# A change to a kernel

A Trainium2 kernel in raw Bass. Each change is traced through the code before it is run; then its result is given, and at the end why.

## The inputs

The reference program's inputs, by name, type and shape:

~~~text
x: float32 [100000, 128]
src: int32 [25000]
dst: int32 [25000]
edge_attr_3: float32 [25000, 3]
L0_gnn_W1: float32 [128, 128]
L0_gnn_att1: float32 [256]
L0_gnn_b1: float32 [128]
L0_gnn_W2: float32 [128, 128]
L0_gnn_att2: float32 [256]
L0_gnn_b2: float32 [128]
L0_gnn_prelu_a: float32 []
L1_gnn_W1: float32 [131, 128]
L1_gnn_b1: float32 [128]
L1_gnn_W2: float32 [128, 128]
L1_gnn_b2: float32 [128]
L1_gnn_gamma: float32 [128]
L1_gnn_beta: float32 [128]
~~~

## The kernel

This version passes the check below. Parts that the changes do not touch are left out, as marked.

~~~python
import concourse.bass as bass
import concourse.mybir as mybir
from contextlib import ExitStack
F32 = mybir.dt.float32
F16 = mybir.dt.float16
I32 = mybir.dt.int32
ALU = mybir.AluOpType
ACT = mybir.ActivationFunctionType
AX = mybir.AxisListType
P = 128
N = 100000
D = 128
E = 25000
T = 196
# ... lines 15 to 19 left out
LOW_BITS = 15
LOW = 2 ** LOW_BITS - 1
WIDE = 256
MERGED = 512
HALF = P // 2
ABSENT = EP
ROWS = EP + P
W = 132
EPS = 1e-5
LAST = P - 1
LEFT = E - LAST * T
HUGE = 1.0e38
PARTS = 2
PT = T // PARTS
DVE_END, POOL_END = 20, 50
G = 7
C = T // G
# ... lines 37 to 43 stand in the diff
    def __init__(self, n=0):
        self.n, self.base, self.start = n, 0, 0
    def next(self, by=1):
        self.n += by
        return self.base + self.n
    def loop(self, turn, each):
        self.start = self.base + self.n
        self.base, self.n = turn * each + self.start, 0
    def end(self, turns, each):
        assert self.n == each, (self.n, each)
        self.base, self.n = self.start + turns * each, 0
class Finished(Tally):
    def __init__(self, eng, sem, n=0):
        Tally.__init__(self, n)
        self.eng, self.sem = eng, sem
    def after(self, ins):
        ins.then_inc(self.sem, 1)
        self.eng.wait_ge(self.sem, self.next())
def over_chunks(eng, body, tallies=()):
    turns = C // 2 - 1
    with eng.Fori(0, turns, 1) as i:
        for tally, each in tallies:
            tally.loop(i, 2 * each)
        body(i * 2, 0, False)
        body(i * 2 + 1, 1, False)
    for tally, each in tallies:
        tally.end(turns, 2 * each)
    body(C - 2, 0, False)
    body(C - 1, 1, True)
def turns(eng, n, depth, body, tallies=(), unrolled=0):
    warm = depth + depth % 2
    def live(c):
        return [0 <= c - k < n for k in range(depth + 1)]
# ... lines 77 to 89 stand in the diff
    if not isinstance(value, int) or value > 0:
        eng.wait_ge(sem, value)
def squares(nc, fin, rows, less_mean, unused, total):
    for g, place in enumerate(unused):
        ins = nc.scalar.activation(place, rows[:, g, :], ACT.Square, bias=less_mean[:, g:g + 1],
                                   accum_out=total[:, g:g + 1])
    fin.after(ins)
def semaphore(nc, ctx, name):
    handle = nc.alloc_semaphore(name)
    ctx.callback(nc.clear_and_free_semaphores, [handle])
    return handle
def phase(nc):
    ctx = ExitStack()
    ctx.callback(nc.all_engine_barrier, sem_only=True)
    return ctx
def row(ap):
    return ap.rearrange("p a n -> p (a n)")
def program(nc, x, src, dst, edge_attr, w1, att1, b1, w2, att2, b2, prelu_a,
            m1, mb1, m2, mb2, gamma, beta, out):
    ctx = ExitStack()
    with ctx:
        def sb(name, shape, dt=F32):
            return ctx.enter_context(nc.sbuf_tensor(name, shape, dt))
        def dram(name, shape, dt=F32):
            return nc.dram_tensor(name, shape, dt, kind="Internal").ap()
        big = sb("big", [P, T + 1, W])
# ... lines 116 to 122 left out
        before = sb("before", [P, P])
# ... lines 124 to 133 left out
        rows_ = {n: sb("row_" + n, [P, D]) for n in ("b1", "b2", "mb2", "gamma", "beta", "wi1", "wj1", "wi2", "wj2")}
# ... lines 135 to 141 left out
        orders = {}
        for o in ("d", "s"):
            orders[o] = {n: sb(f"{o}_{n}", [P, T]) for n in
                         ("prev", "new", "same", "next", "runs", "tail", "fix", "start")}
            orders[o].update({n: sb(f"{o}_{n}", [P, P]) for n in ("from_before", "from_later", "sel_before", "sel_later")})
            orders[o].update({n: sb(f"{o}_{n}", [P, 1]) for n in ("has_new",)})
            orders[o]["extra"] = sb(f"{o}_extra", [P, W])
# ... lines 149 to 153 left out
        ai, aj, top, ex, coef = (sb(n, [P, T]) for n in ("ai", "aj", "top", "ex", "coef"))
# ... lines 155 to 171 left out
        B = dict(locals())
# ... lines 173 to 179 left out
def shifted_loads(eng, dest, source, sem):
    eng.dma_start(dest[0:1, 1:T], source[0:T - 1].rearrange("(p t) -> p t", p=1)).then_inc(sem, 16)
    eng.dma_start(dest[1:LAST, :], source[T - 1:LAST * T - 1].rearrange("(p t) -> p t", t=T)).then_inc(sem, 16)
    eng.dma_start(dest[LAST:P, 0:LEFT + 1], source[LAST * T - 1:E].rearrange("(p t) -> p t", p=1)).then_inc(sem, 16)
# ... lines 184 to 194 left out
class RowSort:
    def __init__(self, nc, ctx, B, name, banks, signs, work, ready, home, aside):
        self.nc, self.B, self.aside = nc, B, aside
        self.banks, self.signs, self.work, self.ready, self.home = banks, signs, work, ready, home
        self.shown, self.turned, self.homeward, self.back = (
            semaphore(nc, ctx, f"{name}_{n}") for n in ("shown", "turned", "homeward", "back"))
    def vector(self, dve, fin, source):
        v, at = self.nc.vector, 0
        fin.after(v.tensor_scalar(self.work[0][:, :], source, self.signs[:, 0:1], None, ALU.mult))
        for level in range(1, 9):
# ... lines 205 to 208 left out
            at = 1 - at
            distance = size // 4
            while distance >= 1:
                fin.after(exchange(v, *pairs_at(self.work[at][:, :], distance), *pairs_at(self.work[1 - at][:, :], distance)))
                at, distance = 1 - at, distance // 2
        for level in range(9, 16):
# ... lines 215 to 220 left out
            while distance > 1:
                fin.after(exchange(v, *taken, *pairs_at(self.work[at][:, :], distance)))
                taken, at, distance = pairs_at(self.work[at][:, :], distance // 2), 1 - at, distance // 2
# ... lines 224 to 227 left out
            while distance > 1:
                fin.after(exchange(v, *taken, *pairs_at(self.work[at][:, :], distance)))
                taken, at, distance = pairs_at(self.work[at][:, :], distance // 2), 1 - at, distance // 2
# ... lines 231 to 243 left out
class Carry:
    def __init__(self, nc, ctx, B, name, bank):
        self.nc, self.B, self.bank = nc, B, bank
        self.last_up, self.row_up, self.most_up, self.col_up = (
            semaphore(nc, ctx, f"{name}_{n}") for n in ("last", "row", "most", "col"))
# ... lines 249 to 263 left out
class Flags:
    def __init__(self, nc, ctx, B, o, diag):
        self.nc, self.B, self.o = nc, B, o
        self.own, self.cols_up, self.rows_up, self.sent, self.came = (
            semaphore(nc, ctx, f"{o}_f_{n}") for n in ("own", "cols", "rows", "sent", "came"))
        self.diag_f, self.diag_l = diag[:, 0:P], diag[:, P:2 * P]
        self.ones_t, self.spare, self.heads = B["top"], B["ex"], B["coef"]
    def vector(self, dve):
        nc, B, o = self.nc, self.B, self.o
        q, ps = B["orders"][o], B["ps"]
        key = B["dst_key"] if o == "d" else B["s_key"]
        first, last = key[:, 0:1], key[:, T - 1:T]
        fin = Finished(dve, self.own)
# ... lines 277 to 295 left out
        fin.after(nc.vector.scalar_tensor_tensor(out=self.heads[:, :], in0=key[:, :], scalar=-float(PAD_KEY),
                                                 in1=q["new"][:, :], op0=ALU.add, op1=ALU.mult))
        fin.after(nc.vector.tensor_scalar(target[:, :], self.heads[:, :], float(PAD_KEY), None, ALU.add))
    def tensor(self, pe):
        nc, B, ps = self.nc, self.B, self.B["ps"]
# ... lines 301 to 303 left out
        pe.wait_ge(self.own, 4)
        propagate_pe(pe, nc, B, self.o, self.spare, self.sent, self.came, 1)
class Weights:
    def __init__(self, nc, ctx, B, space, zeros):
        self.nc, self.B = nc, B
        self.att_bc = [space[0][:, n * P:n * P + P] for n in range(4)]
        self.wt = [space[1][:, n * P:n * P + P] for n in range(2)]
        self.junk, self.unused = (space[1][:, n * P:n * P + P] for n in (2, 3))
# ... lines 312 to 314 left out
        self.up, self.turned, self.copied, self.spread, self.rows_up, self.absent_row, self.stored = (
            semaphore(nc, ctx, "w_" + n) for n in ("up", "turned", "copied", "spread", "rows_up", "absent_row", "stored"))
    def load(self, sp):
        B = self.B
# ... lines 319 to 328 left out
    def store(self, sp):
        B = self.B
        sp.wait_ge(self.absent_row, 2)
        sp.dma_start(B["hidden"][EP:ROWS, :], self.hid_row[:, :]).then_inc(self.stored, 16)
        sp.dma_start(B["hidden_aj"][EP:ROWS, :], B["aj_absent"][:, :]).then_inc(self.stored, 16)
        sp.dma_start(B["mixed"][EP:ROWS, :], self.zero_row).then_inc(self.stored, 16)
        sp.dma_start(B["mixed_m"][EP:ROWS, :], self.zero_row).then_inc(self.stored, 16)
        sp.wait_ge(self.stored, 64)
    def vector(self, dve, fin):
        nc, B, rows_, ps = self.nc, self.B, self.B["rows_"], self.B["ps"]
# ... lines 339 to 350 left out
        fin.after(nc.vector.tensor_scalar(self.junk, rows_["beta"][:, :], 1.0 / D, 0.0, ALU.mult, ALU.add,
                                          accum_out=B["beta_mean"][:, :]))
        fin.after(nc.vector.tensor_scalar(self.junk, rows_["b1"][:, :], -1.0, 0.0, ALU.mult, ALU.max))
        fin.after(nc.vector.scalar_tensor_tensor(out=self.hid_row[:, 0:D], in0=self.junk, scalar=B["drop"][:, 0:1],
                                                 in1=rows_["b1"][:, :], op0=ALU.mult, op1=ALU.add))
# ... lines 356 to 358 left out
        nc.vector.scalar_tensor_tensor(
            out=self.unused, in0=self.hid_row[:, 0:D], scalar=1.0, in1=rows_["wi2"][:, :],
            op0=ALU.mult, op1=ALU.mult, accum_out=self.hid_row[:, D:D + 1]).then_inc(self.absent_row, 2)
    def tensor(self, pe):
        nc, B, ps = self.nc, self.B, self.B["ps"]
# ... lines 364 to 372 left out
def shifted_loads(eng, dest, source, sem):
    eng.dma_start(dest[0:1, 1:T], source[0:T - 1].rearrange("(p t) -> p t", p=1)).then_inc(sem, 16)
    eng.dma_start(dest[1:LAST, :], source[T - 1:LAST * T - 1].rearrange("(p t) -> p t", t=T)).then_inc(sem, 16)
    eng.dma_start(dest[LAST:P, 0:LEFT + 1], source[LAST * T - 1:E].rearrange("(p t) -> p t", p=1)).then_inc(sem, 16)
def loads(eng, dest, source, first, t, sem):
    rows, left = E // t, E % t
    eng.dma_start(dest[first:first + rows, :], source[0:rows * t].rearrange("(p t) -> p t", t=t)).then_inc(sem, 16)
    eng.dma_start(dest[first + rows:first + rows + 1, 0:left], source[rows * t:E].rearrange("(p t) -> p t", p=1))\
       .then_inc(sem, 16)
def indices(nc, B):
    with phase(nc) as ctx:
        def sb(name, shape, dt=F32):
            return ctx.enter_context(nc.sbuf_tensor(name, shape, dt))
        def sem(name):
            return semaphore(nc, ctx, "i_" + name)
# ... lines 388 to 405 left out
        filled, own, made, pool_own = (sem(n) for n in ("filled", "own", "made", "pool_own"))
# ... lines 407 to 412 left out
        big_in = [sem(f"big{n}") for n in range(4)]
# ... lines 414 to 501 left out
        def quarter(ap):
            return ap.rearrange("p (h n) -> p h n", n=P)
        @block.vector
        def _(dve):
# ... lines 506 to 555 left out
            first = quarter(fs[3][:, :])[:, :, 0:HALF]
# ... lines 557 to 561 left out
            at = 0
            for step in range(1, 16):
# ... lines 564 to 568 left out
                at = 1 - at
# ... lines 570 to 598 left out
            at = 1 - at
            for step in range(15, 0, -1):
                distance = HALF >> step if step < 7 else MERGED >> (step - 6)
                given = (sbuf_pairs(v, fin, ps[6], distance, fs[2][:, 0:WIDE]) if step == 6
                         else pairs_at(merge[at][:, :], distance))
                last = unswapped(step, *given, *pairs_at(merge[1 - at][:, :], distance))
                at = 1 - at
# ... lines 606 to 610 left out
            low, high = quarter(merge[at][:, :])[:, :, 0:HALF], quarter(merge[at][:, :])[:, :, HALF:P]
            to = quarter(merge[1 - at][:, :])[:, :, HALF:P][:, :, ::-1]
# ... lines 613 to 635 left out
            fin.after(v.tensor_copy(B["orders"]["d"]["prev"][:, :], prev_i[:, :]))
            fin.after(v.memset(B["orders"]["d"]["prev"][0:1, 0:1], -1.0))
# ... lines 638 to 662 left out
            pe.wait_ge(r_home, 1)
            for h in range(4):
                ins = t.transpose(ps[7][0:HALF, h * P:h * P + P], merge[0][:, h * P + HALF:h * P + P], ident[:, :])
            ins.then_inc(r_back, 1)
            src_carry.tensor(pe, scan_w, WIDE)
            by_edge.tensor(pe)
            weights.tensor(pe)
            d_flags.tensor(pe)
            s_flags.tensor(pe)
def gather_dst(nc, B):
    big, ai, aj, rows_ = B["big"], B["ai"], B["aj"], B["rows_"]
    with phase(nc) as ctx:
        def sem(n):
            return semaphore(nc, ctx, "gd_" + n)
        ring = ctx.enter_context(nc.sbuf_tensor("gd_ring", [P, RING, D], F32))
        junk = [B["tmp_all"][:, g * D:g * D + D] for g in range(G - 1)] + [B["top"][:, 0:D]]
# ... lines 679 to 699 stand in the diff
            for t in range(T):
# ... lines 701 to 707 stand in the diff
                                      in_offset=bass.IndirectOffsetOnAxis(ap=B["dst_gather"][:, t:t + 1], axis=0))\
# ... lines 709 to 726 stand in the diff
            bare.scalar(act)
        @block.tensor
        def _(pe):
            bare.tensor(pe)
        @block.sync
        def _(sp):
            for q in range(C):
                for g in range(G):
                    sp.wait_ge(ring_in[(q % 2) * G + g], 16 * (q // 2) + 16)
                sp.dma_start(table[:, q * G:q * G + G, :], ring[:, (q % 4) * G:(q % 4) * G + G, :])\
                  .then_inc(ring_out[q % 4], 16)
            for n in range(4):
                sp.wait_ge(ring_out[n], 16 * (C // 4))
            sp.wait_ge(packed, 1)
            sp.dma_start(B["record"].rearrange("(p t) c -> p t c", t=T), rec[:, :, :]).then_inc(stored, 16)
            sp.wait_ge(stored, 16)
def propagate(dve, nc, B, o, fin, values, out, spare, sent, came, turn):
    q = B["orders"][o]
# ... lines 745 to 748 left out
    fin.after(nc.vector.scalar_tensor_tensor(out=out[:, :], in0=q["runs"][:, :], scalar=B["ps"][turn][:, 0:1],
                                             in1=out[:, :], op0=ALU.mult, op1=ALU.add))
def propagate_pe(pe, nc, B, o, spare, sent, came, turn):
    pe.wait_ge(sent, turn)
    nc.tensor.matmul(B["ps"][turn][:, 0:1], B["orders"][o]["from_before"][:, :], spare[:, 0:1],
                     start=True, stop=True).then_inc(came, 1)
def edge_logits(dve, nc, B, fin, ai, aj, out, spare):
    fin.after(nc.vector.tensor_tensor(spare, ai, aj, ALU.add))
    fin.after(nc.vector.scalar_tensor_tensor(out=out, in0=spare, scalar=0.2, in1=spare, op0=ALU.mult, op1=ALU.max))
def running_sums(nc, B, o, scale, name, more=None):
    q, big = B["orders"][o], B["big"]
    dve_end, pool_end = (DVE_END, POOL_END) if more is None else (22, 22)
    with phase(nc) as ctx:
        def sem(n):
            return semaphore(nc, ctx, name + n)
        own, act_scaled, pool_scaled, summed, extra_up = (
            sem(n) for n in ("own", "act_scaled", "pool_scaled", "summed", "extra"))
        extra = more(ctx) if more is not None else None
        mask = ctx.enter_context(nc.sbuf_tensor(name + "mask", [P, PARTS, PT + 1], F32))
        block = ctx.enter_context(nc.Block())
        def scale_rows(v, part, first, last):
            a, b = part * PT + first, part * PT + last
            factor = scale[:, a:b].rearrange("p (t a) -> p t a", a=1).to_broadcast([P, b - a, D])
            return v.tensor_tensor(big[:, a:b, 0:D], big[:, a:b, 0:D], factor, ALU.mult)
        if scale is not None:
            @block.scalar
            def _(act):
                for part in reversed(range(PARTS)):
                    with act.Fori(0, (PT - pool_end) // 4, 1) as i:
                        for j in range(4):
                            at = bass.ds(i * 4 + part * PT + pool_end + j, 1)
                            nc.scalar.activation(row(big[:, at, 0:D]), row(big[:, at, 0:D]), ACT.Copy, scale=scale[:, at])\
                                .then_inc(act_scaled, 1)
            @block.gpsimd
            def _(gp):
                if extra is None:
                    for part in reversed(range(PARTS)):
                        scale_rows(nc.gpsimd, part, DVE_END, POOL_END).then_inc(pool_scaled, 1)
                if extra is not None:
                    extra.gather(gp)
        @block.vector
        def _(dve):
            fin = Finished(dve, own)
            nc.vector.memset(mask[:, :, PT], 0.0)
            fin.after(nc.vector.tensor_copy(mask[:, :, 0:PT], q["next"][:, :].rearrange("p (k t) -> p k t", t=PT)))
            for n, part in enumerate(reversed(range(PARTS))):
                if scale is not None:
                    fin.after(scale_rows(nc.vector, part, 0, dve_end))
                    dve.wait_ge(act_scaled, (n + 1) * (PT - pool_end))
                    if extra is None:
# ... lines 799 to 812 left out
def conv_rows(nc, B):
    big, aj = B["big"], B["aj"]
    with phase(nc) as ctx:
        def sem(n):
            return semaphore(nc, ctx, "e1_" + n)
        rows_in = [sem(f"rows{n}") for n in range(4)]
        aj_in = [sem(f"aj{n}") for n in range(4)]
        bare = BareRows(nc, ctx, B, "c1")
# ... lines 821 to 848 left out
def conv_edges(nc, B, layer):
    q, big, ps = B["orders"]["d"], B["big"], B["ps"]
    ai, aj, top, ex, tmp = B["ai"], B["aj"], B["top"], B["ex"], B["tmp"]
    if layer == 1:
        conv_rows(nc, B)
    with phase(nc) as ctx:
        def sem(n):
            return semaphore(nc, ctx, f"m{layer}_" + n)
        own, cols_up, rows_up, shifted, exp_up = (sem(n) for n in ("own", "cols", "rows", "shifted", "exp"))
# ... lines 858 to 908 left out
    with phase(nc) as ctx:
        fixed, stored = (semaphore(nc, ctx, n) for n in (f"w{layer}_fixed", f"w{layer}_stored"))
# ... lines 911 to 917 left out
        def _(dve):
            with dve.Fori(0, T // 14, 1) as i:
                for j in range(14):
                    t = i * 14 + j
                    nc.vector.scalar_tensor_tensor(
                        out=row(big[:, bass.ds(t, 1), 0:130]), in0=q["extra"][:, 0:130], scalar=q["fix"][:, bass.ds(t, 1)],
                        in1=row(big[:, bass.ds(t, 1), 0:130]), op0=ALU.mult, op1=ALU.add).then_inc(fixed, 1)
# ... lines 925 to 929 left out
        def _(sp):
            store_sums(sp, B, layer, stored, fixed)
            sp.wait_ge(stored, 16 * 7)
class Records:
    def __init__(self, nc, ctx, B, share):
        self.nc, self.B = nc, B
        self.first, self.n = sum(SHARES[:share]), SHARES[share]
        self.inn = [semaphore(nc, ctx, f"rec{share}_in{k}") for k in range(4)]
# ... lines 938 to 946 left out
    def arrived(self, eng):
        for k in range(4):
            eng.wait_ge(self.inn[k], 16 * len(range(k, self.n, 4)))
def store_sums(sp, B, layer, stored, fixed):
    table = B["sums"][layer].rearrange("(p t) d -> p t d", t=T)
    part = T // 7
    for c in range(7):
        sp.wait_ge(fixed, part * (c + 1))
        sp.dma_start(table[:, part * c:part * c + part, :], B["big"][:, part * c:part * c + part, :]).then_inc(stored, 16)
def conv_nodes(nc, B, layer):
    q, big, ps, tmp = B["orders"]["s"], B["big"], B["ps"], B["tmp"]
    ai, coef, top, ex = B["ai"], B["coef"], B["top"], B["ex"]
    with phase(nc) as ctx:
        def sem(n):
            return semaphore(nc, ctx, f"n{layer}_" + n)
        big_in = [sem(f"big{n}") for n in range(4)]
        bare = BareRows(nc, ctx, B, f"n{layer}")
# ... lines 964 to 986 left out
    with phase(nc) as ctx:
        def sem(n):
            return semaphore(nc, ctx, f"a{layer}_" + n)
        own, shifted, exp_up, sent, came = (sem(n) for n in ("own", "shifted", "exp", "sent", "came"))
        block = ctx.enter_context(nc.Block())
        @block.vector
        def _(dve):
# ... lines 994 to 997 left out
            nc.vector.tensor_tensor(tmp[1][:, :], ex[:, :], big[:, 0:T, 130], ALU.subtract).then_inc(shifted, 1)
# ... lines 999 to 1025 left out
def first_rows(nc, B):
    ps, rows_ = B["ps"], B["rows_"]
    with phase(nc) as ctx:
        def sem(n):
            return semaphore(nc, ctx, "h_" + n)
        def sb(n, shape):
            return ctx.enter_context(nc.sbuf_tensor("h_" + n, shape, F32))
        own, fixed, turned, copied, product, biased, active, dotted = (
            sem(n) for n in ("own", "fixed", "turned", "copied", "product", "biased", "active", "dotted"))
        stored = [sem(f"stored{n}") for n in range(2)]
# ... lines 1036 to 1042 left out
        junk = sb("junk", [P, 2 * G, D])
# ... lines 1044 to 1046 left out
        def _(dve):
# ... lines 1048 to 1050 left out
            def body(c, pair, slot, live):
                newest, second, third = live
                other = 1 - slot
                if newest:
                    wait(dve, turned, c - 1)
# ... lines 1056 to 1058 left out
                if third:
                    dve.wait_ge(active, c - 1)
                    dve.wait_ge(biased, c - 1)
                    wait(dve, stored[slot], (pair - 1) * 16)
                    wait(dve, kept, c - 2)
# ... lines 1064 to 1066 left out
                    for g in range(G):
                        at = bass.ds(c * G + (g - 2 * G), 1)
# ... lines 1069 to 1074 left out
                    ins.then_inc(dotted, 1)
                    dve.wait_ge(dotted, c - 1)
                    nc.vector.tensor_copy(B["ai2_s"][:, bass.ds(c * G - 2 * G, G)], hid[slot][:, :, D]).then_inc(kept, 1)
# ... lines 1078 to 1088 left out
        def _(pe):
            def body(c, pair, slot, live):
                if not live[0]:
                    return
                pe.wait_ge(fixed, c + 1)
                for g, o in enumerate(bank_rows(ps, 2 * slot)):
                    ins = nc.tensor.transpose(o, full[slot][:, g, 0:D], B["ident"][:, :])
                ins.then_inc(turned, 1)
                pe.wait_ge(copied, c + 1)
                wait(pe, biased, c - 1)
                for g, o in enumerate(bank_rows(ps, 4 + 2 * slot)):
                    ins = nc.tensor.matmul(o, flipped[slot][:, g * D:g * D + D], B["w1s"][:, :], start=True, stop=True)
                ins.then_inc(product, 1)
            turns(pe, C, 2, body)
        @block.scalar
        def _(act):
            def body(c, pair, slot, live):
                other = 1 - slot
                if live[0]:
                    act.wait_ge(turned, c + 1)
                    wait(act, product, c - 1)
                    nc.scalar.activation(flipped[slot][:, 0:4 * D], ps[2 * slot][:, 0:4 * D], ACT.Copy)
                    nc.scalar.activation(flipped[slot][:, 4 * D:G * D], ps[2 * slot + 1][:, 0:3 * D], ACT.Copy)\
                        .then_inc(copied, 1)
                if live[1]:
                    act.wait_ge(biased, c)
                    nc.scalar.activation(below[other][:, :, :], pre[other][:, :, :], ACT.Relu, scale=-1.0)\
                        .then_inc(active, 1)
            turns(act, C, 2, body)
        @block.sync
        def _(sp):
            table = B["hidden"][0:EP, :].rearrange("(p t) c -> p t c", t=T)
            def body(c, slot, last):
                sp.wait_ge(dotted, c + 1)
                sp.dma_start(table[:, bass.ds(c * G, G), :], hid[slot][:, :, :]).then_inc(stored[slot], 16)
# ... lines 1124 to 1126 left out
            for n in range(2):
                sp.wait_ge(stored[n], 16 * (C // 2))
def wide(ap, g):
    return ap.rearrange("p (a d) -> p a d", a=1).to_broadcast([ap.shape[0], g, D])
class BareRows:
    def __init__(self, nc, ctx, B, name, beside=None):
        self.nc, self.B, self.n, self.beside = nc, B, BARE_CHUNKS[name], beside
        order = list(BARE_CHUNKS)
        assert sum(BARE_CHUNKS.values()) == DC and self.n % 2 == 0
        self.first = sum(BARE_CHUNKS[k] for k in order[:order.index(name)])
        def sem(n):
            return semaphore(nc, ctx, f"z{name}_" + n)
        def sb(n, shape):
            return ctx.enter_context(nc.sbuf_tensor(f"z{name}_" + n, shape, F32))
        self.own, self.act_own, self.x_free, self.below_up, self.clipped, self.mean_up, self.var_up = (
            sem(n) for n in ("own", "act_own", "x_free", "below_up", "clipped", "mean_up", "var_up"))
        self.roots_up, self.roots_turned, self.roots_row, self.factor_up, self.u_up, self.u_var_up, self.done, self.spread_up = (
            sem(n) for n in ("roots_up", "roots_turned", "roots_row", "factor_up", "u_up", "u_var_up", "done", "spread_up"))
        self.x_in, self.stored = ([sem(f"{n}{k}") for k in range(2)] for n in ("x_in", "stored"))
        self.x, self.v, self.result = ([sb(f"{n}{k}", [DP, DG, D]) for k in range(2)] for n in ("x", "v", "result"))
        self.below = sb("below", [DP, DG, D])
        self.factor, self.unused = ([B["ps"][first + g // 4][0:DP, (g % 4) * D:(g % 4) * D + D] for g in range(DG)]
                                    for first in (0, 3))
        self.mean = [sb(f"mean{k}", [DP, DG]) for k in range(2)]
        self.sum, self.squares, self.u_sum, self.u_mean, self.u_squares, self.u_dev, self.u_inv = (
            sb(n, [DP, DG]) for n in ("sum", "squares", "u_sum", "u_mean", "u_squares", "u_dev", "u_inv"))
        self.dev, self.inv = sb("dev", [DP, 2, DG]), sb("inv", [DP, 4, 32])
        self.spread, self.inv_row = sb("spread", [P, DG, D]), sb("inv_row", [P, DP])
    def vector(self, dve):
        v, B = self.nc.vector, self.B
        fin = Finished(dve, self.own)
        b2, beta = B["rows_"]["b2"][0:DP, :], B["rows_"]["beta"][0:DP, :]
        v.memset(self.inv[:, :, :], 0.0)
        v.memset(self.spread[64:P, :, :], 0.0)
        for g in range(DG):
            v.tensor_scalar(self.spread[0:32, g, :], B["ones"][0:32, :], B["ident"][0:32, g:g + 1], None, ALU.mult)
            ins = v.tensor_scalar(self.spread[32:64, g, :], B["rows_"]["gamma"][32:64, :], B["ident"][32:64, 32 + g:33 + g],
                                  None, ALU.mult)
        ins.then_inc(self.spread_up, 1)
        dve.wait_ge(self.spread_up, 1)
# ... lines 1167 to 1174 stand in the diff
            if middle:
                dve.wait_ge(self.var_up, c - 1)
                v.reciprocal(self.inv[:, 0:2, 0:DG], self.dev[:, :, :]).then_inc(self.roots_up, 1)
            if new:
                dve.wait_ge(self.clipped, c)
                dve.wait_ge(self.x_free, c)
                for g in range(DG):
                    ins = v.scalar_tensor_tensor(out=self.v[other][:, g, :], in0=self.below[:, g, :],
                                                 scalar=B["drop"][0:DP, 0:1], in1=self.v[other][:, g, :],
                                                 op0=ALU.mult, op1=ALU.add, accum_out=self.sum[:, g:g + 1])
# ... lines 1185 to 1190 stand in the diff
            if old:
                dve.wait_ge(self.u_var_up, c - 2)
                fin.after(v.reciprocal(self.u_inv[:, :], self.u_dev[:, :]))
                result = self.result[other]
                for g in range(DG):
                    ins = v.tensor_scalar(result[:, g, :], result[:, g, :], self.u_mean[:, g:g + 1],
                                          self.u_inv[:, g:g + 1], ALU.add, ALU.mult)
                ins.then_inc(self.done, 1)
            if middle:
                dve.wait_ge(self.factor_up, c - 1)
                if old:
                    dve.wait_ge(self.done, c - 2)
                wait(dve, self.stored[slot], (pair - 1) * 16)
                u = self.result[slot]
                for g in range(DG):
                    ins = v.scalar_tensor_tensor(out=u[:, g, :], in0=self.v[slot][:, g, :], scalar=self.mean[slot][:, g:g + 1],
                                                 in1=self.factor[g], op0=ALU.add, op1=ALU.mult,
                                                 accum_out=self.u_sum[:, g:g + 1])
# ... lines 1209 to 1213 left out
    def scalar(self, act):
        a, B = self.nc.scalar, self.B
        fin = Finished(act, self.act_own)
        eps, eps_sq = B["eps"][0:DP, 0:1], B["eps_sq"][0:DP, 0:1]
        def body(c, pair, slot, live):
            ahead, new, middle, old = live
            other = 1 - slot
            if middle:
                act.wait_ge(self.roots_turned, c - 1)
                a.activation(self.inv_row[:, :], B["ps"][6][:, 0:DP], ACT.Copy).then_inc(self.roots_row, 1)
            if new:
                act.wait_ge(self.mean_up, c)
                if self.beside is not None and (not isinstance(c, int) or c + 1 < self.n):
                    act.wait_ge(self.x_free, c)
                    self.load(act, c + 1, other)
                squares(self.nc, fin, self.v[other], self.mean[other], self.unused, self.squares)
                a.activation(self.dev[:, 0, :], self.squares[:, :], ACT.Sqrt, bias=eps, scale=1.0 / D)
                a.activation(self.dev[:, 1, :], self.squares[:, :], ACT.Sqrt, bias=eps_sq, scale=(1.0 + EPS) / D)\
                    .then_inc(self.var_up, 1)
                act.wait_ge(self.var_up, c)
            if ahead:
                act.wait_ge(self.below_up, c + 1)
                a.activation(self.below[:, :, :], self.below[:, :, :], ACT.Relu, scale=-1.0).then_inc(self.clipped, 1)
            if middle:
                act.wait_ge(self.u_up, c - 1)
                if old and self.beside is not None:
                    self.store(act, c - 3, other)
                squares(self.nc, fin, self.result[slot], self.u_mean, self.unused, self.u_squares)
                a.activation(self.u_dev[:, :], self.u_squares[:, :], ACT.Sqrt, bias=eps, scale=1.0 / D)\
                    .then_inc(self.u_var_up, 1)
            elif old and self.beside is not None:
                self.store(act, c - 3, other)
        if self.beside is not None:
# ... lines 1247 to 1249 left out
        if self.beside is not None:
            for slot in range(2):
                act.wait_ge(self.stored[slot], 16 * (self.n // 2))
    def at(self, table, c):
        rows = DP * DG
        flat = table[self.first * rows:(self.first + self.n) * rows, :].rearrange("(c p g) d -> c p g d", p=DP, g=DG)
        return flat[bass.ds(c, 1), :, :, :].rearrange("c p g d -> (c p) g d")
    def load(self, eng, c, slot):
        eng.dma_start(self.x[slot][:, :, :], self.at(self.B["x"], c)).then_inc(self.x_in[slot], 16)
    def store(self, eng, c, slot):
        eng.wait_ge(self.done, c + 1)
        eng.dma_start(self.at(self.B["out"], c), self.result[slot][:, :, :]).then_inc(self.stored[slot], 16)
    def tensor(self, pe):
        t, ps = self.nc.tensor, self.B["ps"]
        pe.wait_ge(self.spread_up, 1)
        def body(c, pair, slot, live):
            if not live[2]:
                return
            pe.wait_ge(self.roots_up, c - 1)
            t.transpose(ps[6][:, 0:DP], self.inv[:, :, :].rearrange("p k g -> p (k g)"), self.B["ident"][0:DP, 0:DP])\
             .then_inc(self.roots_turned, 1)
            pe.wait_ge(self.roots_row, c - 1)
            for bank in range(3):
                first, last = bank * 4, min(bank * 4 + 4, DG)
                ins = t.matmul(ps[bank][0:DP, 0:(last - first) * D], self.inv_row[:, :],
                               self.spread[:, first:last, :].rearrange("p g d -> p (g d)"), start=True, stop=True)
            ins.then_inc(self.factor_up, 1)
        turns(pe, self.n, 3, body)
    def sync(self, sp):
# ... lines 1279 to 1296 left out
        for slot in range(2):
            sp.wait_ge(self.stored[slot], 16 * (self.n // 2))
def second_rows(nc, B):
    ps, rows_ = B["ps"], B["rows_"]
    with phase(nc) as ctx:
        def sem(n):
            return semaphore(nc, ctx, "g_" + n)
        def sb(n, shape):
            return ctx.enter_context(nc.sbuf_tensor("g_" + n, shape, F32))
        own, act_own, fixed, turned, copied, product, biased, added, clipped, mean_up, var_up, roots_up = (
            sem(n) for n in ("own", "act_own", "fixed", "turned", "copied", "product", "biased", "added", "clipped",
                             "mean_up", "var_up", "roots_up"))
        y_up, y_turned, y_copied, y_product, m_up, factor_up, u_up, u_var_up, done, z_free = (
# ... lines 1310 to 1325 left out
        def _(dve):
# ... lines 1327 to 1331 left out
            def body(c, pair, slot, live):
# ... lines 1333 to 1350 left out
                if third:
                    fin.after(vec.reciprocal(inv[:, :, :], dev[:, :, :]))
                    dve.sem_inc(roots_up, 1)
                    wait(dve, y_stored[slot], (pair - 1) * 16)
                    wait(dve, y_turned, c - 2)
# ... lines 1356 to 1359 left out
                if newest:
                    wait(dve, turned, c - 1)
# ... lines 1362 to 1364 left out
                if oldest:
# ... lines 1366 to 1370 left out
                    ins.then_inc(done, 1)
                if second:
                    dve.wait_ge(clipped, c)
                    dve.wait_ge(added, c * 2)
                    for g in range(G):
                        ins = vec.scalar_tensor_tensor(out=v[other][:, g, :], in0=pre[:, g, :], scalar=B["drop"][:, 0:1],
                                                       in1=v[other][:, g, :], op0=ALU.mult, op1=ALU.add,
                                                       accum_out=total[:, g:g + 1])
# ... lines 1379 to 1381 left out
                if third:
                    dve.wait_ge(factor_up, c - 1)
                    wait(dve, z_free, c - 3)
                    if oldest:
                        dve.wait_ge(done, c - 2)
# ... lines 1387 to 1396 left out
        def _(pe):
            def body(c, pair, slot, live):
                newest, second, third, oldest = live
                if third:
                    pe.wait_ge(y_up, c - 1)
                    wait(pe, y_copied, c - 2)
                    for g, o in enumerate(bank_rows(ps, 4)):
                        ins = nc.tensor.transpose(o, ys[slot][:, g, :], B["ident"][:, :])
                    ins.then_inc(y_turned, 1)
                if newest:
                    pe.wait_ge(fixed, c + 1)
                    wait(pe, copied, c)
                    for g, o in enumerate(bank_rows(ps, 0)):
                        ins = nc.tensor.transpose(o, full[slot][:, g, 0:D], B["ident"][:, :])
                    ins.then_inc(turned, 1)
                    pe.wait_ge(copied, c + 1)
                    wait(pe, biased, c)
                    for g, o in enumerate(bank_rows(ps, 2)):
                        ins = nc.tensor.matmul(o, flipped[:, g * D:g * D + D], B["w2s"][:, :], start=True, stop=True)
                    ins.then_inc(product, 1)
                if third:
                    pe.wait_ge(y_copied, c - 1)
                    wait(pe, m_up, c - 2)
                    for g, o in enumerate(bank_rows(ps, 6)):
                        ins = nc.tensor.matmul(o, y_flipped[:, g * D:g * D + D], B["m1s"][:, :], start=True, stop=True)
                    ins.then_inc(y_product, 1)
            turns(pe, C, 3, body)
        def copy_flipped(dest, first, sem_up):
            nc.scalar.activation(dest[:, 0:4 * D], ps[first][:, 0:4 * D], ACT.Copy)
            nc.scalar.activation(dest[:, 4 * D:G * D], ps[first + 1][:, 0:3 * D], ACT.Copy).then_inc(sem_up, 1)
        @block.scalar
        def _(act):
            fin = Finished(act, act_own)
            def body(c, pair, slot, live):
                newest, second, third, oldest = live
                if second:
                    act.wait_ge(added, c * 2)
                    nc.scalar.activation(pre[:, :, :], pre[:, :, :], ACT.Relu, scale=-1.0).then_inc(clipped, 1)
                if third:
                    act.wait_ge(roots_up, c - 1)
                    for g in range(G):
                        ins = nc.scalar.activation(factor[:, g, :], rows_["gamma"][:, :], ACT.Identity,
                                                   bias=inv[:, 0, g:g + 1], scale=inv[:, 1, g:g + 1])
                    ins.then_inc(factor_up, 1)
                    act.wait_ge(y_turned, c - 1)
                    wait(act, y_product, c - 2)
                    copy_flipped(y_flipped, 4, y_copied)
                if newest:
                    act.wait_ge(turned, c + 1)
                    wait(act, product, c)
                    copy_flipped(flipped, 0, copied)
                if second:
                    act.wait_ge(mean_up, c)
                    squares(nc, fin, v[1 - slot], mean[1 - slot], [pre[:, g, :] for g in range(G)], sq)
                    nc.scalar.activation(dev[:, 0, :], sq[:, :], ACT.Sqrt, bias=B["eps"][:, 0:1], scale=1.0 / D)
                    nc.scalar.activation(dev[:, 1, :], sq[:, :], ACT.Sqrt, bias=B["eps_sq"][:, 0:1],
                                         scale=(1.0 + EPS) / D).then_inc(var_up, 1)
                if third:
                    act.wait_ge(u_up, c - 1)
                    squares(nc, fin, result[slot], u_mean, [factor[:, g, :] for g in range(G)], u_sq)
                    nc.scalar.activation(u_dev[:, :], u_sq[:, :], ACT.Sqrt, bias=B["eps"][:, 0:1], scale=1.0 / D)\
                        .then_inc(u_var_up, 1)
                    act.wait_ge(y_product, c - 1)
                    wait(act, m_stored, (c - 2) * 16)
                    copy_flipped(ms, 6, m_up)
            turns(act, C, 3, body, [(fin, 2)])
        @block.sync
        def _(sp):
# ... lines 1465 to 1473 left out
            def at(table, c):
                return table.rearrange("(p t) d -> p t d", t=T)[:, bass.ds(c * G, G), :]
            def body(c, slot, last):
                sp.wait_ge(y_up, c + 1)
                sp.dma_start(at(B["mixed"][0:EP, :], c), ys[slot][:, :, :]).then_inc(y_stored[slot], 16)
                sp.wait_ge(m_up, c + 1)
                sp.dma_start(at(B["mixed_m"][0:EP, :], c), ms[:, :].rearrange("p (g d) -> p g d", d=D)).then_inc(m_stored, 16)
            over_chunks(sp, body)
            sp.wait_ge(attr_in, 16 * (2 + 2 * G))
            for n in range(2):
                sp.wait_ge(y_stored[n], 16 * (C // 2))
            sp.wait_ge(m_stored, 16 * C)
        @block.gpsimd
        def _(gp):
            def gather(c):
                for g in range(G):
                    wait(gp, x_in[g], 16 * c)
# ... lines 1491 to 1494 left out
            for c in range(C + 3):
                if c < C:
                    wait(gp, added, 2 * c - 2)
# ... lines 1498 to 1503 left out
def scatter_chunk(gp, B, name, result, done, scattered, c):
    gp.wait_ge(done, c + 1)
    for g in range(G):
        t = c * G + g
        gp.indirect_dma_start(out=B["out"], out_offset=bass.IndirectOffsetOnAxis(ap=B[name][:, t:t + 1], axis=0),
                              in_=result[c % 2][:, g, :], in_offset=None, bounds_check=N - 1, oob_is_err=False)\
# ... lines 1510 to 1514 left out
def edge_network(nc, B):
    ps, rows_, big = B["ps"], B["rows_"], B["big"]
    with phase(nc) as ctx:
        def sem(n):
            return semaphore(nc, ctx, "u_" + n)
        def sb(n, shape):
            return ctx.enter_context(nc.sbuf_tensor("u_" + n, shape, F32))
        own, act_own, cleared, sliced, turned, copied, product, summed = (
            sem(n) for n in ("own", "act_own", "cleared", "sliced", "turned", "copied", "product", "summed"))
        big_in = [sem(f"big{n}") for n in range(G)]
# ... lines 1525 to 1544 left out
        def _(sp):
            table = B["x_dst"].rearrange("(p t) d -> p t d", t=T)
            def rows_of(c, pair, slot, live):
                new, _, old = live
                if new:
                    wait(sp, x_free, c - 1)
# ... lines 1551 to 1608 left out
            def body(c, slot, last):
                pe.wait_ge(sliced, c + 1)
                nc.tensor.transpose(ps[slot][0:4 * G, 0:P], piece[slot][:, :], B["ident"][:, :]).then_inc(turned, 1)
                pe.wait_ge(copied, c + 1)
                for n, wd in ((0, 4 * D), (1, 3 * D)):
                    ins = nc.tensor.matmul(ps[2 + 2 * slot + n][:, 0:wd], flipped[slot][:, :],
                                           B["edge_w"][:, n * 4 * D:n * 4 * D + wd], start=True, stop=True)
                ins.then_inc(product, 1)
# ... lines 1617 to 1620 left out
            def body(c, pair, slot, live):
                new, last = live
                if new:
                    act.wait_ge(turned, c + 2)
                    nc.scalar.activation(flipped[slot][:, :], ps[slot][0:4 * G, 0:P], ACT.Copy).then_inc(copied, 1)
                    act.wait_ge(below_up, c + 1)
                    nc.scalar.activation(below[:, :, :], below[:, :, :], ACT.Relu, scale=-1.0).then_inc(clipped, 1)
                if last:
                    act.wait_ge(summed, c)
                    act.wait_ge(cleared, 1)
                    rows = big[:, bass.ds(c * G - G, G), 0:D]
                    nc.scalar.activation(rows, rows, ACT.Gelu)
                if new:
                    act.wait_ge(mean_up, c + 1)
                    act.wait_ge(cleared, 1)
                    squares(nc, fin, ys[slot], mean, bank_rows(ps, 6), sq)
                    nc.scalar.activation(dev[:, :], sq[:, :], ACT.Sqrt, bias=B["eps"][:, 0:1], scale=1.0 / D).then_inc(var_up, 1)
            turns(act, C, 1, body, [(fin, 1)])
    running_sums(nc, B, "d", None, "su_")
    with phase(nc) as ctx:
        def sem(n):
            return semaphore(nc, ctx, "v_" + n)
        def sb(n, shape):
            return ctx.enter_context(nc.sbuf_tensor("v_" + n, shape, F32))
        own, act_own, fixed, turned, copied, product, counted, mean_up, var_up, roots_up, factor_up, u_up, u_var_up = (
            sem(n) for n in ("own", "act_own", "fixed", "turned", "copied", "product", "counted", "mean_up", "var_up",
                             "roots_up", "factor_up", "u_up", "u_var_up"))
        done, y_free, z_free, alone_in, alone_free = (
            sem(n) for n in ("done", "y_free", "z_free", "alone_in", "alone_free"))
# ... lines 1650 to 1660 left out
        def _(dve):
            fin, vec = Finished(dve, own), nc.vector
            fin.after(vec.tensor_scalar(B["absent"][:, :], B["dst_start_i"][:, :], float(ABSENT), None, ALU.is_equal))
            def body(c, pair, slot, live):
# ... lines 1665 to 1669 left out
                if second:
# ... lines 1671 to 1686 left out
                    for g in range(G):
                        ins = vec.scalar_tensor_tensor(out=z[other][:, g, :], in0=z[other][:, g, :], scalar=1.0,
                                                       in1=ys[other][:, g, :], op0=ALU.mult, op1=ALU.add,
                                                       accum_out=total[:, g:g + 1])
# ... lines 1691 to 1706 left out
                if third:
# ... lines 1708 to 1714 left out
                    for g in range(G):
                        ins = vec.scalar_tensor_tensor(out=result[slot][:, g, :], in0=result[slot][:, g, :], scalar=1.0,
                                                       in1=y_beta[slot][:, g, :], op0=ALU.mult, op1=ALU.add,
                                                       accum_out=u_total[:, g:g + 1])
# ... lines 1719 to 1725 left out
            def body(c, slot, last):
                pe.wait_ge(fixed, c + 1)
                for g, o in enumerate(bank_rows(ps, 0)):
                    ins = nc.tensor.transpose(o, full[slot][:, g, 0:D], B["ident"][:, :])
                ins.then_inc(turned, 1)
                pe.wait_ge(copied, c + 1)
                pe.wait_ge(counted, c)
                for g, o in enumerate(bank_rows(ps, 2)):
                    ins = nc.tensor.matmul(o, flipped[:, g * D:g * D + D], B["m2s"][:, :], start=True, stop=True)
                ins.then_inc(product, 1)
# ... lines 1736 to 1739 left out
            def body(c, pair, slot, live):
                newest, second, third, oldest = live
                if third:
                    act.wait_ge(roots_up, c - 1)
                    for g in range(G):
                        ins = nc.scalar.activation(factor[g], rows_["gamma"][:, :], ACT.Copy, scale=inv[:, g:g + 1])
                    ins.then_inc(factor_up, 1)
                if second:
                    act.wait_ge(mean_up, c)
                    squares(nc, fin, z[1 - slot], mean[1 - slot], unused, sq)
                    nc.scalar.activation(dev[:, :], sq[:, :], ACT.Sqrt, bias=B["eps"][:, 0:1], scale=1.0 / D)\
                        .then_inc(var_up, 1)
                if newest:
                    act.wait_ge(turned, c + 1)
                    wait(act, product, c)
                    nc.scalar.activation(flipped[:, 0:4 * D], ps[0][:, 0:4 * D], ACT.Copy)
                    nc.scalar.activation(flipped[:, 4 * D:G * D], ps[1][:, 0:3 * D], ACT.Copy).then_inc(copied, 1)
                if third:
                    act.wait_ge(u_up, c - 1)
                    squares(nc, fin, result[slot], u_mean, unused, u_sq)
                    nc.scalar.activation(u_dev[:, :], u_sq[:, :], ACT.Sqrt, bias=B["eps"][:, 0:1], scale=1.0 / D)\
                        .then_inc(u_var_up, 1)
# ... lines 1762 to 1808 left out
~~~

## The check

Each version is built for the chip and then run in the instruction-level simulator with its race detector on. The run must end, and the outputs must be finite and agree with the reference within bounds. A version can fail by a data race, a semaphore race, a deadlock, NaN or inf, wrong values, a read of memory that it has not written, or a refusal by the build. The simulator fills memory that was never written with NaN and refuses most reads of bytes that still belong to an earlier tile.

## Change 1, to the kernel above

~~~diff
--- before.py
+++ after.py
@@ -37,7 +37,7 @@
 DP = 125
 DG = 10
 DC = N // (DP * DG)
-BARE_CHUNKS = {"g": 14, "n0": 18, "c1": 32, "n1": 16}
+BARE_CHUNKS = {"g": 6, "n0": 20, "c1": 36, "n1": 18}
 RING = 4 * G
 SHARES = (24, 126, 46)
 class Tally:
@@ -77,13 +77,14 @@
     for c in range(warm):
         body(c, c // 2, c % 2, live(c))
     pairs = (n - warm) // 2 - unrolled
-    with eng.Fori(0, pairs, 1) as i:
+    if pairs > 0:
+        with eng.Fori(0, pairs, 1) as i:
+            for tally, each in tallies:
+                tally.loop(i, 2 * each)
+            for slot in range(2):
+                body(i * 2 + (warm + slot), i + warm // 2, slot, [True] * (depth + 1))
         for tally, each in tallies:
-            tally.loop(i, 2 * each)
-        for slot in range(2):
-            body(i * 2 + (warm + slot), i + warm // 2, slot, [True] * (depth + 1))
-    for tally, each in tallies:
-        tally.end(pairs, 2 * each)
+            tally.end(pairs, 2 * each)
     for c in range(n - 2 * unrolled, n + depth):
         body(c, c // 2, c % 2, live(c))
 def wait(eng, sem, value):
@@ -679,21 +680,33 @@
         rec = B["back"]
         ring_in = [sem(f"in{n}") for n in range(2 * G)]
         ring_out = [sem(f"out{n}") for n in range(4)]
-        own, dotted, packed, stored = (sem(n) for n in ("own", "dotted", "packed", "stored"))
+        dotted, packed, stored = (sem(n) for n in ("dotted", "packed", "stored"))
         table = B["x_dst"].rearrange("(p t) d -> p t d", t=T)
-        def aj_dots(dve, c, slot):
-            wait(dve, dotted, c * 2)
-            for half in range(2):
+        def dots(dve, c, half):
+            wait(dve, dotted, c * 8 + half * 4)
+            for quarter in range(2):
+                done = c * 8 + half * 4 + quarter * 2
+                first = c * 4 * G + half * 2 * G + quarter * G
                 for g in range(G):
-                    dve.wait_ge(ring_in[half * G + g], c * 16 + 16)
-                    at = slot * 2 * G + half * G + g
-                    ins = nc.vector.scalar_tensor_tensor(out=junk[g], in0=ring[:, at, :], scalar=1.0,
-                                                         in1=rows_["wj1"][:, :], op0=ALU.mult, op1=ALU.mult,
-                                                         accum_out=aj[:, bass.ds(c * 2 * G + half * G + g, 1)])
+                    dve.wait_ge(ring_in[quarter * G + g], (c * 2 + half) * 16 + 16)
+                    ins = nc.vector.scalar_tensor_tensor(
+                        out=junk[g], in0=ring[:, half * 2 * G + quarter * G + g, :], scalar=1.0, in1=rows_["wj1"][:, :],
+                        op0=ALU.mult, op1=ALU.mult, accum_out=aj[:, bass.ds(first + g, 1)])
                 ins.then_inc(dotted, 1)
-                if half == 0:
-                    dve.wait_ge(dotted, c * 2 + 1)
-        bare = BareRows(nc, ctx, B, "g", aj_dots)
+                dve.wait_ge(dotted, done + 1)
+                for g in range(G):
+                    at = bass.ds(first + g, 1)
+                    ins = nc.vector.scalar_tensor_tensor(out=junk[g], in0=row(big[:, at, 0:D]), scalar=1.0,
+                                                         in1=rows_["wi1"][:, :], op0=ALU.mult, op1=ALU.mult,
+                                                         accum_out=ai[:, at])
+                ins.then_inc(dotted, 1)
+                if quarter == 0:
+                    dve.wait_ge(dotted, done + 2)
+            if isinstance(c, int) and c == T // (4 * G) - 1:
+                dve.wait_ge(dotted, 4 * C // 2)
+                nc.vector.tensor_copy(rec[:, :, 0], B["orders"]["d"]["start"][:, :])
+                nc.vector.tensor_copy(rec[:, :, 1], ai[:, :]).then_inc(packed, 1)
+        bare = BareRows(nc, ctx, B, "g", dots)
         block = ctx.enter_context(nc.Block())
         @block.gpsimd
         def _(gp):
@@ -701,7 +714,7 @@
                 group, half = t // G, (t // G) % 2
                 if t % G == 0 and group >= 4:
                     gp.wait_ge(ring_out[group % 4], 16 * (group // 4))
-                    gp.wait_ge(dotted, group - 3)
+                    gp.wait_ge(dotted, 2 * (group - 4) + 1)
                 if group >= 2:
                     gp.wait_ge(ring_in[half * G + t % G], 16 * (group // 2))
                 gp.indirect_dma_start(out=ring[:, t % RING, :], out_offset=None, in_=B["x"],
@@ -709,18 +722,6 @@
                   .then_inc(ring_in[half * G + t % G], 16)
         @block.vector
         def _(dve):
-            fin = Finished(dve, own)
-            with dve.Fori(0, C, 1) as i:
-                fin.loop(i, 1)
-                for g in range(G):
-                    at = bass.ds(i * G + g, 1)
-                    ins = nc.vector.scalar_tensor_tensor(out=junk[g], in0=row(big[:, at, 0:D]), scalar=1.0,
-                                                         in1=rows_["wi1"][:, :], op0=ALU.mult, op1=ALU.mult,
-                                                         accum_out=ai[:, at])
-                fin.after(ins)
-            fin.end(C, 1)
-            nc.vector.tensor_copy(rec[:, :, 0], B["orders"]["d"]["start"][:, :])
-            nc.vector.tensor_copy(rec[:, :, 1], ai[:, :]).then_inc(packed, 1)
             bare.vector(dve)
         @block.scalar
         def _(act):
@@ -1167,8 +1168,9 @@
         def body(c, pair, slot, live):
             ahead, new, middle, old = live
             other = 1 - slot
-            if ahead and self.beside is not None:
-                self.beside(dve, c, slot)
+            besides = self.beside is not None and (ahead or (isinstance(c, int) and c == self.n))
+            if besides:
+                self.beside(dve, c, 0)
             if new:
                 v.scalar_tensor_tensor(out=self.v[other][:, :, :], in0=self.x[other][:, :, :], scalar=2.0, in1=wide(b2, DG),
                                        op0=ALU.mult, op1=ALU.add).then_inc(self.x_free, 1)
@@ -1185,6 +1187,8 @@
                 fin.after(ins)
                 v.tensor_scalar(self.mean[other][:, :], self.sum[:, :], -1.0 / D, None, ALU.mult).then_inc(self.mean_up, 1)
                 dve.wait_ge(self.mean_up, c)
+            if besides:
+                self.beside(dve, c, 1)
             if ahead:
                 dve.wait_ge(self.x_in[slot], pair * 16 + 16)
                 v.tensor_tensor(self.below[:, :, :], self.x[slot][:, :, :], wide(b2, DG), ALU.add).then_inc(self.below_up, 1)
~~~

### Trace

1. The hunks, in order.
   - `BARE_CHUNKS` becomes g 6, n0 20, c1 36, n1 18. This sets `self.n` and `self.first` for each `BareRows`.
   - `turns` puts the `Fori` and the tallies' `loop`/`end` under `if pairs > 0`.
   - `gather_dst`: semaphore `own` goes. `aj_dots` becomes `dots(dve, c, half)`, which does four groups of seven per c, both aj and ai. It touches `ring`, `junk`, `big`, `ai`, `aj`, `dotted`, `ring_in`, and also `rec` and `packed`.
   - The gpsimd wait on `dotted` becomes `2 * (group - 4) + 1`.
   - The separate ai loop and the two `rec` copies leave the vector block.
   - `BareRows.vector` calls `beside` twice per body, with 0 and with 1, for `ahead` or for an integer c equal to `self.n`.

2. Chunk counts. `DC` = 100000 / 1250 = 80, and 6 + 20 + 36 + 18 = 80. All four are even, so both parts of the assert `sum(...) == DC and self.n % 2 == 0` hold. `self.first` is 0, 6, 26, 62, and the last range ends at 80. Every row of x is covered once.

3. `turns` with n = 6 and depth 3. `warm` = 3 + 1 = 4 and `(6 - 4) // 2` = 1.
   - With `unrolled` 0 there is one loop trip (c = 4, 5), then integers 6, 7, 8.
   - With `unrolled` 1 there are 0 pairs, then `range(4, 9)`.
   - The call for DVE and the one for ACT are in left-out lines, so which value they pass is not visible. Either way bodies 0 to 8 run once each.
   - Does skipping `tally.end` spoil `Finished`? With no loop, `base` and `n` simply continue, so the next `self.base + self.n` stays right. In either case c = 6 comes from the final Python `range` and is an int.

4. How often is `beside` called? `ahead` is true for c = 0 to 5, and c = 6 meets `isinstance(c, int) and c == self.n`. That is seven values of c, two halves, two quarters: 28 groups, equal to C = T / G = 196 / 7. First group: `first` = 0. c = 3, half 1, quarter 0: `first` = 84 + 14 = 98, group 14. Last: 168 + 14 + 7 = 189, columns 189 to 195, inside T.

5. Ring indices. Group k = 4c + 2*half + quarter is written at `t % RING`, with RING 28, so slots 7*(k % 4) on. The read uses `half * 2 * G + quarter * G + g`, the same slots. gpsimd increments `ring_in[(k % 2) * G + g]`, and the value for group k is 16 * (k // 2) + 16. DVE waits for `(c * 2 + half) * 16 + 16` and k // 2 = 2c + half, so they match. Could two gathers fill one semaphore together? `gp.wait_ge(ring_in[half * G + t % G], 16 * (group // 2))` keeps one in flight per semaphore, so the full count means the rows landed.

6. Ring reuse. Each group raises `dotted` twice: group k's aj dots bring it to 2k + 1, its ai dots to 2k + 2. gpsimd, before group 4, waits for 1, the aj dots of group 0. Before group 27 it waits for 2*23 + 1 = 47, the aj dots of group 23. The ai dots do not read the ring. The store side is held by `ring_out[group % 4]` at `16 * (group // 4)`. The overwrite is ordered against both readers.

7. Reuse of `junk` on DVE. The Trainium skill's VectorE page warns that the pipeline drain does not make a same-engine read-after-write safe, so completions deserve care here. Between aj and ai dots stands `dve.wait_ge(dotted, done + 1)`. Between quarters stands `done + 2`. Between halves stands `wait(dve, dotted, c * 8 + half * 4)`. For c = 3, half 1 this is 28, and group 14 begins with 28 increments made. Each rewrite of `junk` has its wait.

8. The block removed from the vector engine carried `fin.after(ins)`, whose last wait covered all of `ai` before `tensor_copy(rec[:, :, 1], ai[:, :])`. Its replacement is:
   `if isinstance(c, int) and c == T // (4 * G) - 1:` then `dve.wait_ge(dotted, 4 * C // 2)`.
   T // 28 - 1 = 6, and 4 * 28 // 2 = 56. Total increments over the phase: 28 groups times 2 = 56. As a total the number is right. In which call is it met?

9. Indentation decides. The `if` stands at the level of `for quarter in range(2):`, after that loop and directly in `dots`. It does not test `half`. At c = 6 `BareRows.vector` calls `self.beside(dve, c, 0)` first, and `self.beside(dve, c, 1)` only later in the same body.

10. Running c = 6, half 0 by hand.
    - Before it: c = 0 to 5, eight increments each, gives 48. Entry wait `c * 8 + 0` = 48 passes.
    - Quarter 0, group 24: `dotted` goes to 49, wait 49, then 50, wait 50.
    - Quarter 1, group 25: 51, wait 51, then 52.
    - Then the `if` is true, and DVE waits for `dotted` >= 56.
    The four missing increments belong to groups 26 and 27, issued by `beside(dve, 6, 1)`, which sits behind this wait in the same DVE stream.

11. Could anything else raise `dotted`? It is created in `gather_dst`, and its only `then_inc` lines are the two in `dots`, both on VectorE. gpsimd only waits on it, and sync, ACT and PE do not name it in that phase's printed lines. The count stays at 52 on every schedule.

12. Does gpsimd stop first, for another reason? Its last waits on other engines are 47 on `dotted` and `ring_out` counts fed by sync, so all gathers complete. ACT and PE also stall, since mean, roots and `done` for the last chunks come from DVE.

13. Remaining places. A second consequence of the missing `half` test, two executions of the `rec` copies and two increments of `packed`, is never reached. SBUF use does not grow: no tensor is added. The operands of the new dots are SBUF tensors on VectorE, of the same form as in the removed code.

14. Weighing. The chunk sums, ring slots, gather counts and junk reuse close on their lines. The wait for 56 inside the half 0 call at c = 6 can see only 52, independent of timing, and no earlier fault was found in the printed lines. The forecast is a deadlock in `gather_dst`, with VectorE waiting on `dotted` for increments that its own later instructions would make.

Verdict before the run: it deadlocks (chance of passing: 3 in 100).

### Result

The version deadlocked.

~~~text
DeadlockException: Deadlock detected!
simulate(): machine quiescent with 49 timeline(s) still parked — deadlock:
  core 0 I-4108: parked on SemWait { wait: SyncWait { sync_type: semaphore, id: 118, ant_name: Some("gd_dotted"), wait_mode: sem_ge_imm, wait_value: Some(56), wait_reg: None }, receive_overhead_ns: 7 }
  core 0 I-4416: parked on SemWait { wait: SyncWait { sync_type: semaphore, id: 129, ant_name: Some("zg_roots_turned"), wait_mode: sem_ge_imm, wait_value: Some(5), wait_reg: None }, receive_overhead_ns: 8 }
[cut]
~~~

## Trying a fix

Steps 9 to 11 found it: `gd_dotted` with `wait_value: Some(56)` is the wait in `dots`, reached with half 0. `zg_roots_turned` at 5 is ScalarE's wait at c = 6, a follower. The message is cut. The closing block must run only in half 1.

~~~diff
--- before.py
+++ after.py
@@ -703,5 +703,5 @@
                 if quarter == 0:
                     dve.wait_ge(dotted, done + 2)
-            if isinstance(c, int) and c == T // (4 * G) - 1:
+            if half == 1 and isinstance(c, int) and c == T // (4 * G) - 1:
                 dve.wait_ge(dotted, 4 * C // 2)
                 nc.vector.tensor_copy(rec[:, :, 0], B["orders"]["d"]["start"][:, :])
~~~

Half 0 at c = 6 now returns after 52 increments; half 1 adds four, so the wait for 56 is met and covers every column of `ai`. The `rec` copies run once and `packed` rises once, as `sync` expects. What remains is a fault that the deadlock hid: the new chunk counts, such as six chunks for "g", act on `turns` calls in left-out lines, and later phases have not run yet. The printed counts close. Chance of passing: 87 in 100.

The patched version passed the check.

The run confirms that the phase ends and that the outputs, with the new chunk counts and both sets of dots in `dots`, pass in the simulator; the patched version was not run on a chip. The patch cures the fault: the wait for 56 stays and moves behind the increments it counts. No order is added, and no overlap or part of the change is given up. The shift of chunk counts was not tested alone.

## Why change 1 failed

The deciding rule comes from the code: an in-order stream cannot pass a wait whose missing increments it issues later. Before the change, `fin.after(ins)` put each wait behind the increment it counted, and the `rec` copies stood once, after the whole loop.

A chip would hang too (not run); the Trainium skill's page on debugging hangs lists unsatisfiable semaphore waits as a cause.

The trace in hindsight. The forecast was right, and by the real cause. Steps 9 and 10 decided it, and step 11 closed the way out: nothing else raises `dotted`.

Step 3 met left-out `turns` calls and showed that c = 6 is an integer with `unrolled` 0 or 1. Step 12 expected ACT to stall as well, and the message bears that out. Step 13's second consequence, `packed` raised twice, is absent from the patched version because of `half == 1`. The pass supports steps 2 to 7 in the simulator only.

To carry over. When a phase's final total wait moves into a helper that is called several times per step, count, for each call that meets the condition, the increments that can come before the wait itself, those made earlier in the same call included. Increments that the same engine issues only after the wait, as in a later call, cannot satisfy it.
